# A change to a kernel

A Trainium2 kernel in raw Bass. Each change is traced through the code before it is run; then its result is given, and at the end why.

## The inputs

From the reference program:

~~~python
kernel_name = 'mk_adaln_attn_ffn_d1_seqx_r8_2bda4a'
~~~

The reference program's inputs, by name, type and shape:

~~~text
x: float32 [64, 32, 512]
cond_128: float32 [64, 128]
fside_S_0: float32 [32]
L0_cond_W0: float32 [128, 128]
L0_cond_b0: float32 [128]
L0_cond_W1: float32 [128, 128]
L0_cond_b1: float32 [128]
L0_cond_W2: float32 [128, 8]
L0_cond_b2: float32 [8]
L0_cond_weight: float32 [8, 32, 32, 1]
L0_cond_bias_k: float32 [8, 32]
L0_attn_Wq: float32 [512, 4096]
L0_attn_bq: float32 [4096]
L0_attn_Wk: float32 [512, 4096]
L0_attn_bk: float32 [4096]
L0_attn_Wv: float32 [512, 4096]
L0_attn_bv: float32 [4096]
L0_attn_Wo: float32 [4096, 512]
L0_attn_bo: float32 [512]
L0_attn_gq: float32 [4096]
L0_attn_gk: float32 [4096]
L0_cond2_weight: float32 [32, 8, 9]
L0_cond2_c_weight: float32 [32, 128]
L0_ffn_qweight_t: int8 [512, 512]
L0_ffn_wscale: float32 [512]
L0_ffn_bias: float32 [512]
~~~

## The kernel

This version passes the check below.

~~~python
from contextlib import ExitStack
import numpy as np
import concourse.bass as bass
from concourse import mybir
BATCH, SEQ, DM = 64, 32, 512
ROWS = BATCH * SEQ
P = 128
QUADS = P // SEQ
GROUPS = ROWS // P
HALVES = 2
HG = GROUPS // HALVES
HROWS = HG * P
CHUNK = 512
CHUNKS = HROWS // CHUNK
HEADS, HD = 32, 128
INNER = HEADS * HD
KT = DM // P
PAIRS = HEADS // 2
PIECE = 2 * KT * HD
VN = 4 * HD
NEXP = 8
CD = 128
TAPS, TPAR = 9, 4
TSETS = -(-TAPS // TPAR)
PAD = TAPS // 2
XW = DM + 2 * PAD
EPS = 1e-6
SCALE = float(HD) ** -0.5
QMAX = 127.0
ROUND = 1.5 * 2.0 ** 23
PACK = {}
_at = 0
for _name, _n in (("cT", BATCH), ("cTq", BATCH), ("w0", HD), ("w1", HD), ("b0", 1), ("b1", 1), ("w2", NEXP),
                  ("b2", NEXP), ("mix", SEQ * NEXP), ("kb", SEQ), ("kbl", SEQ),
                  ("sign", 1), ("pick", NEXP), ("ccw", SEQ), ("fside", 1), ("convw", TSETS * SEQ),
                  ("bq", HEADS), ("bk", HEADS), ("bv", HEADS), ("gq", HEADS), ("gk", HEADS)):
    PACK[_name] = slice(_at, _at + _n)
    _at += _n
PACK_COLS = _at
UNITS = PAIRS * HG
PROJ = 4 * HEADS
PIECES = HEADS + 2 * PAIRS
VTILES = HEADS // 4 * HG
def program(nc, x, pack, rowc, wqk, wvo, qw, out):
    f32, f32r, bf16 = mybir.dt.float32, mybir.dt.float32r, mybir.dt.bfloat16
    i8, i32 = mybir.dt.int8, mybir.dt.int32
    ACT = mybir.ActivationFunctionType
    ALU = mybir.AluOpType
    AX = mybir.AxisListType.X
    x1d = nc.dram_tensor("x1_scratch", (ROWS, DM), f32).ap()
    ctx = ExitStack()
    with ctx:
        def sb(name, shape, dt, stack=ctx):
            return stack.enter_context(nc.sbuf_tensor(name, shape, dt))
        def sem(name):
            return ctx.enter_context(nc.semaphore(name))
        cst = sb("cst", [P, PACK_COLS], f32)
        rows = sb("rows", [P, 3, DM], f32)
        ones = sb("ones", [P, P], f32)
        hc = sb("hc", [P, 5, HEADS], f32)
        hcur = [sb(f"hcur{i}", [P, 5], f32) for i in range(2)]
        convb = sb("convb", [P, GROUPS], f32)
        att = sb("att", [P, GROUPS, NEXP], f32)
        amt = sb("amt", [P, 2 * GROUPS], f32)
        bvp = [sb(f"bvp{i}", [P, 2], f32) for i in range(2)]
        mixT = sb("mixT", [P, GROUPS, SEQ], f32)
        attd = sb("attd", [P, GROUPS, NEXP], f32)
        atts = sb("atts", [P, GROUPS], f32)
        yacc = sb("yacc", [P, HG, DM], f32)
        def c_(name):
            return cst[:, PACK[name]]
        attn = ExitStack()
        hTh = sb("hTh", [P, KT, HROWS], f32r, attn)
        hTl = sb("hTl", [P, KT, HROWS], f32r, attn)
        sc = sb("sc", [P, HEADS * HG * SEQ], f32, attn)
        xin = sc[:, 0:HG * DM]
        prod = sc[:, HG * DM:HG * DM + 2 * 4 * SEQ * NEXP]
        raw = [sb(f"raw{i}", [P, PIECE], f32, attn) for i in range(2)]
        wv = [sb(f"wv{i}", [P, 2, 2 * PIECE], f32r, attn) for i in range(2)]
        w1h = [wv[1][:, 0, i * PIECE:(i + 1) * PIECE] for i in range(2)]
        w1l = [wv[1][:, 1, i * PIECE:(i + 1) * PIECE] for i in range(2)]
        woh = [sb(f"woh{i}", [P, PIECE], f32r, attn) for i in range(2)]
        wol = [sb(f"wol{i}", [P, PIECE], f32r, attn) for i in range(2)]
        mean = sb("mean", [P, HG * SEQ + HG], f32, attn)
        rr = sb("rr", [P, HG, SEQ], f32, attn)
        bd = sb("bd", [P, HG, P], f32, attn)
        bdb = sb("bdb", [P, HG, P], f32r, attn)
        bsh = sb("bsh", [P, 2, HG, SEQ], f32, attn)
        onesr = sb("onesr", [P, P], f32r, attn)
        phase = ExitStack()
        acc = sb("acc", [P, 2, HROWS], f32, phase)
        qk = [[sb(f"{n}T{i}", [P, HROWS], f32, phase) for i in range(2)] for n in "qk"]
        sq = [sb(f"sq{i}", [P, CHUNK], f32, phase) for i in range(4)]
        phase.close()
        phase = ExitStack()
        gel1 = sb("gel1", [P, BATCH], f32, phase)
        gel2 = sb("gel2", [P, BATCH], f32, phase)
        gw = sb("gw", [P, BATCH, NEXP], f32, phase)
        phase.close()
        phase = ExitStack()
        vt = sb("vt", [P, HG, VN], f32, phase)
        oh = [sb(f"oh{i}", [P, 2, P], f32r, phase) for i in range(2)]
        ol = [sb(f"ol{i}", [P, 2, P], f32r, phase) for i in range(2)]
        pt = [sb(f"pt{i}", [P, 2, HG, P], f32, phase) for i in range(2)]
        sma = sb("sma", [P, 2 * HG, SEQ], f32, phase)
        smb = sb("smb", [P, 2 * HG, SEQ], f32, phase)
        smx = sb("smx", [P, 2 * HG], f32, phase)
        smr = sb("smr", [P, 2 * HG], f32, phase)
        phase.close()
        attn.close()
        ffn = ExitStack()
        SL = 4
        xim = [sb(f"xim{i}", [P, QUADS, XW], f32, ffn) for i in range(SL)]
        xg = [sb(f"xg{i}", [P, DM], f32, ffn) for i in range(SL)]
        qwi = sb("qwi", [P, KT, DM], i8, ffn)
        qwb = sb("qwb", [P, KT, DM], bf16, ffn)
        ident = sb("ident", [P, P], bf16, ffn)
        yc = [sb(f"yc{i}", [P, DM], f32, ffn) for i in range(2)]
        qf = [sb(f"qf{i}", [P, DM], f32, ffn) for i in range(2)]
        qr = [sb(f"qr{i}", [P, DM], f32, ffn) for i in range(2)]
        qb = [sb(f"qb{i}", [P, DM], bf16, ffn) for i in range(2)]
        qT = [sb(f"qTr{i}", [P, KT, P], bf16, ffn) for i in range(2)]
        st = [sb(f"st{i}", [P, 4], f32, ffn) for i in range(SL)]
        zz = [sb(f"zz{i}", [P, DM], f32, ffn) for i in range(2)]
        zo = [sb(f"zo{i}", [P, DM], f32, ffn) for i in range(SL)]
        ffn.close()
        ps = ctx.enter_context(nc.psum_tensor("ps", [P, 8, 512], f32))
        s_cst = sem("s_cst")
        s_rows = sem("s_rows")
        s_x = sem("s_x")
        s_raw = [sem("s_raw0"), sem("s_raw1")]
        s_cut = sem("s_cut")
        s_split = sem("s_split")
        s_init = sem("s_init")
        s_gs = sem("s_gs")
        s_hc = sem("s_hc")
        s_bv = sem("s_bv")
        s_mlp = sem("s_mlp")
        s_gel = sem("s_gel")
        s_rep = sem("s_rep")
        s_att = sem("s_att")
        s_atx = sem("s_atx")
        s_mp = sem("s_mp")
        s_mp1 = sem("s_mp1")
        s_mix = sem("s_mix")
        s_bd = sem("s_bd")
        s_bsh = sem("s_bsh")
        s_bdb = sem("s_bdb")
        s_ht = sem("s_ht")
        s_hth = sem("s_hth")
        s_htl = sem("s_htl")
        s_yi = sem("s_yi")
        s_proj = sem("s_proj")
        s_pev = sem("s_pev")
        s_acc = sem("s_acc")
        s_sc = sem("s_sc")
        s_sev = sem("s_sev")
        s_tot = sem("s_tot")
        s_mean = sem("s_mean")
        s_sqrt = sem("s_sqrt")
        s_sm = sem("s_sm")
        s_exp = sem("s_exp")
        s_pt = sem("s_pt")
        s_v = sem("s_v")
        s_vev = sem("s_vev")
        s_pv = sem("s_pv")
        s_oh = sem("s_oh")
        s_ol = sem("s_ol")
        s_y = sem("s_y")
        s_ya = sem("s_ya")
        s_x1 = sem("s_x1")
        s_qw = sem("s_qw")
        s_fin = sem("s_fin")
        s_qwb = sem("s_qwb")
        s_xim = [sem(f"s_xim{i}") for i in range(SL)]
        s_xg = [sem(f"s_xg{i}") for i in range(SL)]
        s_ptz = sem("s_ptz")
        s_cv = sem("s_cv")
        s_yc = sem("s_yc")
        s_q = sem("s_q")
        s_tr = sem("s_tr")
        s_qT = sem("s_qT")
        s_d = sem("s_d")
        s_xb = sem("s_xb")
        s_z = sem("s_z")
        s_zo = sem("s_zo")
        s_out = [sem(f"s_out{i}") for i in range(SL)]
        VB, Y0, S0, O0 = (0, 1, 6, 7), 2, 4, 4
        def rnd(t):
            return t.bitcast(f32)
        VLEAD = 9
        YLEAD = VLEAD + 1
        FILL, TURN = YLEAD + 2, 4 * HG
        PT = TURN // HG
        TURNS = UNITS // TURN - 1
        def run_units(eng, step):
            for k in range(FILL):
                step(0, k)
            with eng.Fori(0, TURNS) as i:
                for k in range(FILL, FILL + TURN):
                    step(i, k)
            for k in range(FILL, TURN + YLEAD):
                step(TURNS, k)
        def live(i, k):
            return k >= 0 and not (isinstance(i, int) and TURN * i + k >= UNITS)
        def run_groups(eng, step):
            for k in range(2 * SL - 1):
                step(0, k)
            with eng.Fori(0, GROUPS // SL - 2) as i:
                for k in range(2 * SL - 1, 3 * SL - 1):
                    step(i, k)
            for k in range(2 * SL - 1, 3 * SL - 1):
                step(GROUPS // SL - 2, k)
        def there(i, k):
            return k >= 0 and not (isinstance(i, int) and SL * i + k >= GROUPS)
        def products(c):
            n = 4 * SEQ * NEXP
            return prod[:, (c % 2) * n:(c % 2 + 1) * n].rearrange("p (g m e) -> p g m e", g=4, e=NEXP)
        def mix_products(eng, c):
            wide = [P, 4, SEQ, NEXP]
            return eng.tensor_tensor(
                products(c), c_("mix").rearrange("p (o m e) -> p o m e", o=1, e=NEXP).to_broadcast(wide),
                att[:, 4 * c:4 * c + 4, :].rearrange("p g (o e) -> p g o e", o=1).to_broadcast(wide), ALU.mult)
        block = ctx.enter_context(nc.Block())
        @block.sync
        def _(sp):
            sp.dma_start(cst[:], pack).then_inc(s_cst, 16)
            xr = x.rearrange("(h g p) n -> h p g n", h=HALVES, p=P)
            x1r = x1d.rearrange("(h g p) n -> h p g n", h=HALVES, p=P)
            xo = xin.rearrange("p (g n) -> p g n", g=HG)
            for h in range(HALVES):
                if h:
                    sp.wait_ge(s_pt, h * PAIRS)
                sp.dma_start(xo, xr[h]).then_inc(s_x, 16)
                for s in range(2):
                    if h:
                        sp.wait_ge(s_split, h * PIECES + s - 1)
                    sp.dma_start(raw[s][:], wqk[s]).then_inc(s_raw[s], 16)
                if h:
                    sp.wait_ge(s_ya, h * UNITS)
                    sp.dma_start(x1r[h - 1], yacc[:]).then_inc(s_x1, 16)
                with sp.Fori(1, HEADS // 2) as i:
                    for s in range(2):
                        sp.wait_ge(s_split, 2 * i + (h * PIECES + s - 1))
                        sp.dma_start(raw[s][:], wqk[bass.ds(2 * i + s, 1)].rearrange("a p n -> p (a n)")
                                     ).then_inc(s_raw[s], 16)
                with sp.Fori(0, PAIRS) as i:
                    for s in range(2):
                        sp.wait_ge(s_split, 2 * i + (h * PIECES + HEADS + s - 1))
                        sp.dma_start(raw[s][:], wvo[bass.ds(2 * i + s, 1)].rearrange("a p n -> p (a n)")
                                     ).then_inc(s_raw[s], 16)
            chan = x1d.rearrange("(g q i) n -> g i q n", q=QUADS, i=SEQ)
            rowg = x1d.rearrange("(g p) n -> g p n", p=P)
            outg = out.rearrange("(g p) n -> g p n", p=P)
            def load(g, s):
                for t in range(TPAR):
                    sp.dma_start(xim[s][32 * t:32 * t + 32, :, PAD - t:PAD - t + DM],
                                 chan[bass.ds(g, 1)].rearrange("a i q n -> i (a q) n")).then_inc(s_xim[s], 16)
            def rows_in(g, s):
                sp.dma_start(xg[s][:], rowg[bass.ds(g, 1)].rearrange("a p n -> p (a n)")).then_inc(s_xg[s], 16)
            def result(g, s):
                sp.wait_ge(s_zo, g + 1)
                sp.dma_start(outg[bass.ds(g, 1)].rearrange("a p n -> p (a n)"), zo[s][:]).then_inc(s_out[s], 16)
            sp.wait_ge(s_fin, 1)
            sp.wait_ge(s_x1, 16)
            for c in range(CHUNKS):
                for s in range(c * SL // CHUNKS, (c + 1) * SL // CHUNKS):
                    load(s, s)
                sp.wait_ge(s_ya, HALVES * UNITS - HG + (c + 1) * HG // CHUNKS)
                g = slice(c * HG // CHUNKS, (c + 1) * HG // CHUNKS)
                sp.dma_start(x1r[HALVES - 1][:, g], yacc[:, g]).then_inc(s_x1, 16)
            for s in range(SL):
                rows_in(s, s)
            for s in range(SL):
                sp.wait_ge(s_cv, s + 1)
                load(s + SL, s)
            sp.wait_ge(s_x1, 16 * (HALVES - 1 + CHUNKS))
            with sp.Fori(1, GROUPS // SL - 1) as i:
                for s in range(SL):
                    sp.wait_ge(s_cv, SL * i + s + 1)
                    load(SL * i + s + SL, s)
                    result(SL * i + s - SL, s)
                    rows_in(SL * i + s, s)
            for g in range(GROUPS - SL, GROUPS):
                result(g - SL, g % SL)
                rows_in(g, g % SL)
            for g in range(GROUPS - SL, GROUPS):
                result(g, g % SL)
            for s in range(SL):
                sp.wait_ge(s_out[s], 16 * (GROUPS // SL))
        @block.gpsimd
        def _(pool):
            pool.dma_start(rows[:], rowc).then_inc(s_rows, 16)
            nc.gpsimd.memset(ones[:], 1.0).then_inc(s_init, 1)
            nc.gpsimd.memset(bd[:], 0.0).then_inc(s_init, 1)
            nc.gpsimd.memset(rnd(bdb[:]), 0.0).then_inc(s_init, 1)
            nc.gpsimd.memset(rnd(onesr[:]), 1.0).then_inc(s_init, 1)
            def split(h, k, s, n, used, hi, lo):
                if used:
                    pool.wait_ge(*used)
                pool.wait_ge(s_raw[s], 16 * n)
                nc.gpsimd.tensor_tensor(hi, raw[s][:], ones[:, 0:1].to_broadcast([P, PIECE]), ALU.mult
                                        ).then_inc(s_cut, 1)
                pool.wait_ge(s_cut, h * PIECES + k + 1)
                nc.gpsimd.tensor_tensor(lo, raw[s][:], rnd(hi), ALU.subtract).then_inc(s_split, 1)
            pool.wait_ge(s_cst, 16)
            pool.wait_ge(s_att, 6)
            mix_products(nc.gpsimd, 1).then_inc(s_mp1, 1)
            pool.wait_ge(s_init, 4)
            for h in range(HALVES):
                for s in range(2):
                    split(h, s, s, h * (PIECES // 2) + 1, h and (s_v, h * VTILES), w1h[s], w1l[s])
                with pool.Fori(1, HEADS // 2) as i:
                    for s in range(2):
                        split(h, 2 * i + s, s, h * (PIECES // 2) + i + 1, (s_proj, h * PROJ + 8 * i + 4 * (s - 1)),
                              w1h[s], w1l[s])
                def v_weights(n, slot, m, used):
                    c = slice(m * PIECE, (m + 1) * PIECE)
                    split(h, HEADS + 4 * n + 3 + m, 1 - m, h * (PIECES // 2) + HEADS // 2 + 2 * n + 2 + m, used,
                          wv[slot][:, 0, c], wv[slot][:, 1, c])
                def o_weights(i, s, used):
                    piece = 4 * i + 2 + 3 * s
                    split(h, HEADS + piece, s, h * (PIECES // 2) + HEADS // 2 + 2 * i + 2 + s, used,
                          woh[s][:], wol[s][:])
                for m in range(2):
                    c = slice(m * PIECE, (m + 1) * PIECE)
                    split(h, HEADS + m, m, h * (PIECES // 2) + HEADS // 2 + 1, h and (s_v, h * VTILES),
                          wv[0][:, 0, c], wv[0][:, 1, c])
                o_weights(0, 0, h and (s_y, h * UNITS))
                pool.wait_ge(s_sc, h * HEADS + HEADS)
                pool.wait_ge(s_acc, h * PROJ + PROJ)
                for s in range(2):
                    nc.gpsimd.memset(pt[s][:], 0.0).then_inc(s_ptz, 1)
                for m in range(2):
                    v_weights(0, 1, m, (s_proj, (h + 1) * PROJ))
                o_weights(0, 1, h and (s_y, h * UNITS))
                with pool.Fori(0, HEADS // 8 - 1) as j:
                    for n in range(1, 3):
                        i = 2 * j + n
                        o_weights(i, 0, (s_y, h * UNITS + 2 * HG * i - HG))
                        for m in range(2):
                            v_weights(i, (n + 1) % 2, m, (s_v, h * VTILES + HG * i))
                        o_weights(i, 1, (s_y, h * UNITS + 2 * HG * i))
                for s in range(2):
                    split(h, PIECES - 2 + s, s, (h + 1) * (PIECES // 2),
                          (s_y, h * UNITS + HG * (PAIRS - 3 + s)), woh[s][:], wol[s][:])
            pool.wait_ge(s_v, HALVES * VTILES)
            pool.wait_ge(s_pt, HALVES * PAIRS)
            nc.gpsimd.memset(ident[:], 0.0).then_inc(s_init, 1)
            for s in range(SL):
                nc.gpsimd.memset(xim[s][:, :, 0:PAD], 0.0)
                last = nc.gpsimd.memset(xim[s][:, :, DM:XW], 0.0)
            last.then_inc(s_fin, 1)
            pool.wait_ge(s_init, 5)
            nc.gpsimd.affine_select(out=ident[:], in_=ident[:], compare_op=ALU.not_equal, fill=1.0, base=0,
                                    pattern=[[-1, P]], channel_multiplier=1).then_inc(s_fin, 1)
            with pool.Fori(0, GROUPS // SL) as i:
                for s in range(SL):
                    pool.wait_ge(s_xg[s], 16 * i + 16)
                    nc.gpsimd.tensor_tensor(xg[s][:], xg[s][:], rows[:, 2, :], ALU.add).then_inc(s_xb, 1)
        @block.tensor
        def _(pe):
            mm = nc.tensor.matmul
            pe.wait_ge(s_cst, 16)
            mm(ps[:, 4, 0:BATCH], c_("w0"), c_("cT"), start=True, stop=True).then_inc(s_mlp, 1)
            for q in range(QUADS):
                last = mm(ps[32 * q:32 * q + 32, 7, 0:GROUPS], c_("ccw"),
                          c_("cTq")[:, q * GROUPS:(q + 1) * GROUPS], start=True, stop=True,
                          tile_position=(0, 32 * q))
            last.then_inc(s_mlp, 1)
            pe.wait_ge(s_gel, 1)
            mm(ps[:, 5, 0:BATCH], c_("w1"), gel1[:], start=True, stop=True).then_inc(s_mlp, 1)
            pe.wait_ge(s_rep, 1)
            pe.wait_ge(s_init, 4)
            for q in range(QUADS):
                last = mm(ps[32 * q:32 * q + 32, 6, 0:GROUPS * NEXP], ones[:, 0:32],
                          gw[:].rearrange("p (g q) e -> p q g e", q=QUADS)[:, q], start=True, stop=True,
                          tile_position=(0, 32 * q))
            last.then_inc(s_mlp, 1)
            def proj(h, i, s, first):
                pe.wait_ge(s_split, h * PIECES + i + 1)
                for m in range(4):
                    if not first:
                        pe.wait_ge(s_pev, h * PROJ + 4 * i + m - 3)
                    elif m < 2:
                        pe.wait_ge(s_htl, h * 2 * KT + (m + 1) * KT + 1 - m)
                    c = m % 2
                    for kt in range(KT):
                        w = slice((m // 2) * KT * HD + kt * HD, (m // 2) * KT * HD + (kt + 1) * HD)
                        for j, (a, b) in enumerate(((w1h, hTh), (w1l, hTh), (w1h, hTl))):
                            last = mm(ps[:, m, :], a[s][:, w], b[:, kt, c * CHUNK:(c + 1) * CHUNK],
                                      start=kt == 0 and j == 0, stop=kt == KT - 1 and j == 2)
                    last.then_inc(s_proj, 1)
            def scores(h, i, s, first):
                pe.wait_ge(s_pev, h * PROJ + 4 * i + 4)
                if not first:
                    pe.wait_ge(s_sev, h * HEADS + i - 1)
                for g in range(HG):
                    for q in range(QUADS):
                        r = slice(g * P + 32 * q, g * P + 32 * q + 32)
                        last = mm(ps[32 * q:32 * q + 32, S0 + s, g * SEQ:(g + 1) * SEQ], qk[0][s][:, r],
                                  qk[1][s][:, r], start=True, stop=True, tile_position=(0, 32 * q))
                last.then_inc(s_sc, 1)
            for h in range(HALVES):
                pe.wait_ge(s_x, 16 * h + 16)
                if h:
                    pe.wait_ge(s_vev, h * VTILES)
                def biased(t):
                    if t == 0:
                        pe.wait_ge(s_bdb, h + 1)
                    c = t // KT
                    mm(ps[:, VB[t % 4], :], onesr[:], bdb[:, 4 * c:4 * c + 4, :].rearrange("p g r -> p (g r)"),
                       start=False, stop=True).then_inc(s_ht, 1)
                for t in range(2 * KT):
                    c, kt = t // KT, t % KT
                    if kt == 0:
                        pe.wait_ge(s_bd, CHUNKS * h + c + 1)
                    if t >= 4:
                        pe.wait_ge(s_htl, h * 2 * KT + t - 3)
                    for g in range(4):
                        mm(ps[:, VB[t % 4], g * P:(g + 1) * P],
                           xin[:, (4 * c + g) * DM + kt * P:(4 * c + g) * DM + (kt + 1) * P],
                           bd[:, 4 * c + g, :], start=g == 0, stop=False)
                    if t >= 2:
                        biased(t - 2)
                biased(2 * KT - 2)
                biased(2 * KT - 1)
                if h:
                    pe.wait_ge(s_ya, h * UNITS)
                    pe.wait_ge(s_ol, h * UNITS)
                proj(h, 0, 0, True)
                proj(h, 1, 1, False)
                scores(h, 0, 0, True)
                proj(h, 2, 0, False)
                scores(h, 1, 1, True)
                with pe.Fori(0, HEADS // 4 - 1) as i:
                    for n in range(2, 6):
                        proj(h, 4 * i + n + 1, (n + 1) % 2, False)
                        scores(h, 4 * i + n, n % 2, False)
                proj(h, HEADS - 1, 1, False)
                scores(h, HEADS - 2, 0, False)
                scores(h, HEADS - 1, 1, False)
                pe.wait_ge(s_acc, h * PROJ + PROJ)
                for c in range(CHUNKS):
                    pe.wait_ge(s_sev, h * HEADS + HEADS - 1 + c)
                    mm(ps[:, S0 + c, :], ones[:], acc[:, 1, c * CHUNK:(c + 1) * CHUNK], start=True, stop=True)
                for g in range(HG):
                    last = mm(ps[:, 3, g:g + 1], acc[:, 0, g * P:(g + 1) * P], ones[:, 0:1], start=True, stop=True)
                last.then_inc(s_tot, 1)
                def step(i, k):
                    if live(i, k):
                        n, g, four = k // 2, k // 2 % HG, k // (2 * HG)
                        if k == 0:
                            pe.wait_ge(s_split, h * PIECES + HEADS + 2)
                        elif k % (2 * HG) == 0:
                            pe.wait_ge(s_split, h * PIECES + HEADS + 8 * i + 4 * four + 1)
                        if k >= 8 and k % 2 == 0:
                            pe.wait_ge(s_vev, h * VTILES + TURN // 2 * i + n - 3)
                        for kt in (0, 1) if k % 2 == 0 else (2, 3):
                            c = slice(kt * VN, (kt + 1) * VN)
                            for j, (a, b) in enumerate(((hTh, 0), (hTl, 0), (hTh, 1))):
                                last = mm(ps[:, VB[n % 4], :], a[:, kt, g * P:(g + 1) * P], wv[four % 2][:, b, c],
                                          start=kt == 0 and j == 0, stop=kt == KT - 1 and j == 2)
                        if k % 2:
                            last.then_inc(s_v, 1)
                    u = k - VLEAD
                    if live(i, u):
                        s, g = (u // HG) % 2, u % HG
                        pe.wait_ge(s_vev, h * VTILES + TURN // 2 * i + HG * (u // (2 * HG)) + g + 1)
                        if u >= 2:
                            pe.wait_ge(s_ol, h * UNITS + TURN * i + u - 1)
                        if g == 0:
                            pe.wait_ge(s_pt, h * PAIRS + PT * i + u // HG + 1)
                        for hh in range(2):
                            last = mm(ps[:, O0 + u % 2, hh * P:(hh + 1) * P], vt[:, g, (2 * s + hh) * HD:(2 * s + hh + 1) * HD],
                                      pt[s][:, hh, g, :], start=True, stop=True)
                        last.then_inc(s_pv, 1)
                    u = k - YLEAD
                    if live(i, u):
                        s, g = (u // HG) % 2, u % HG
                        if g == 0:
                            n = u // HG
                            last = isinstance(i, int) and PT * i + n == PAIRS - 1
                            pe.wait_ge(s_split, (h + 1) * PIECES if last else
                                       h * PIECES + HEADS + 8 * i + 2 * n + 3 + n % 2)
                        pe.wait_ge(s_ol, h * UNITS + TURN * i + u + 1)
                        if u >= 2:
                            pe.wait_ge(s_ya, h * UNITS + TURN * i + u - 1)
                        for hh in range(2):
                            for j, (a, b) in enumerate(((oh, woh), (ol, woh), (oh, wol))):
                                last = mm(ps[:, Y0 + u % 2, :], a[u % 2][:, hh, :],
                                          b[s][:, hh * DM:(hh + 1) * DM], start=hh == 0 and j == 0,
                                          stop=hh == 1 and j == 2)
                        last.then_inc(s_y, 1)
                run_units(pe, step)
            def group(i, k):
                if there(i, k):
                    n = SL * i + k
                    pe.wait_ge(s_xim[k % SL], 64 * i + 64 * (k // SL) + 64)
                    if k >= SL:
                        pe.wait_ge(s_yc, n - 3)
                    for t in range(TSETS):
                        for q in range(QUADS):
                            last = mm(ps[32 * q:32 * q + 32, k % SL, :],
                                      c_("convw")[:, t * SEQ:(t + 1) * SEQ],
                                      xim[k % SL][:, q, t * TPAR:t * TPAR + DM], start=t == 0,
                                      stop=t == TSETS - 1, tile_position=(0, 32 * q))
                    last.then_inc(s_cv, 1)
                v = k - 2
                if there(i, v):
                    pe.wait_ge(s_q, 6 * SL * i + 6 * v + 6)
                    if v >= 2:
                        pe.wait_ge(s_qT, SL * i + v - 1)
                    else:
                        pe.wait_ge(s_fin, 2)
                    for kt in range(KT):
                        last = nc.tensor.transpose(ps[:, 4 + v % 2, 0:256].bitcast(bf16)[:, kt * P:(kt + 1) * P],
                                                   qb[v % 2][:, kt * P:(kt + 1) * P], ident[:])
                    last.then_inc(s_tr, 1)
                w = k - 3
                if there(i, w):
                    pe.wait_ge(s_qT, SL * i + w + 1)
                    if w >= 2:
                        pe.wait_ge(s_z, SL * i + w - 1)
                    elif w == 0:
                        pe.wait_ge(s_qwb, 1)
                    for kt in range(KT):
                        last = mm(ps[:, 6 + w % 2, :], qT[w % 2][:, kt, :], qwb[:, kt, :], start=kt == 0,
                                  stop=kt == KT - 1)
                    last.then_inc(s_d, 1)
            pe.wait_ge(s_ya, HALVES * UNITS)
            pe.wait_ge(s_vev, HALVES * VTILES)
            run_groups(pe, group)
        @block.scalar
        def _(act):
            fn = nc.scalar.activation
            act.wait_ge(s_mlp, 1)
            fn(gel1[:], ps[:, 4, 0:BATCH], ACT.Gelu, bias=c_("b0")).then_inc(s_gel, 1)
            act.wait_ge(s_mlp, 3)
            fn(gel2[:], ps[:, 5, 0:BATCH], ACT.Gelu, bias=c_("b1")).then_inc(s_gel, 1)
            act.wait_ge(s_att, 3)
            fn(att[:], att[:], ACT.Exp).then_inc(s_atx, 1)
            def blocks(h):
                act.wait_ge(s_init, 4)
                if h:
                    act.wait_ge(s_ht, h * 2 * KT)
                for c in range(CHUNKS):
                    act.wait_ge(s_mix, CHUNKS * h + c + 1)
                    for q in range(QUADS):
                        r = slice(32 * q, 32 * q + 32)
                        last = fn(bd[r, 4 * c:4 * c + 4, r], mixT[r, h * HG + 4 * c:h * HG + 4 * c + 4, :], ACT.Copy)
                    last.then_inc(s_bd, 1)
            blocks(0)
            for h in range(HALVES):
                for t in range(2 * KT):
                    act.wait_ge(s_ht, h * 2 * KT + t + 1)
                    fn(hTh[:, t % KT, (t // KT) * CHUNK:(t // KT + 1) * CHUNK], ps[:, VB[t % 4], :], ACT.Copy
                       ).then_inc(s_hth, 1)
                def evac(i, s, j, first):
                    n = 2 * i + s
                    fn(hcur[s][:], hc[:, :, bass.ds(n, 1)].rearrange("p a o -> p (a o)"), ACT.Copy).then_inc(s_hc, 1)
                    act.wait_ge(s_hc, h * HEADS + n + 1)
                    bq, bk, _, g, gb = (hcur[s][:, j:j + 1] for j in range(5))
                    for m in range(4):
                        c = slice((m % 2) * CHUNK, (m % 2 + 1) * CHUNK)
                        act.wait_ge(s_proj, h * PROJ + 4 * n + m + 1)
                        if not first:
                            act.wait_ge(s_acc, h * PROJ + 4 * n + m - 3)
                        fn(sq[m][:], ps[:, m, :], ACT.Square, bias=bq if m < 2 else bk)
                        if j and m == 0:
                            act.wait_ge(s_sc, h * HEADS + n - 1)
                        if m < 2:
                            fn(qk[0][s][:, c], ps[:, m, :], ACT.Identity, bias=gb, scale=g).then_inc(s_pev, 1)
                        else:
                            fn(qk[1][s][:, c], ps[:, m, :], ACT.Identity, bias=bk).then_inc(s_pev, 1)
                act.wait_ge(s_gs, 2)
                evac(0, 0, 0, True)
                evac(0, 1, 0, False)
                with act.Fori(1, HEADS // 2) as i:
                    evac(i, 0, 1, False)
                    evac(i, 1, 1, False)
                act.wait_ge(s_mean, 3 * h + 2)
                fn(mean[:], mean[:], ACT.Sqrt).then_inc(s_sqrt, 1)
                def exps(i, n):
                    act.wait_ge(s_sm, h * 6 * PAIRS + 6 * PT * i + 6 * n + 3)
                    fn(smb[:], sma[:], ACT.Exp).then_inc(s_exp, 1)
                exps(0, 0)
                if h + 1 < HALVES:
                    blocks(h + 1)
                def step(i, k):
                    if k % 2 == 0 and live(i, k - 2):
                        n = (k - 2) // 2
                        act.wait_ge(s_v, h * VTILES + TURN // 2 * i + n + 1)
                        if n >= HG:
                            act.wait_ge(s_pv, h * UNITS + TURN * i + 2 * HG * (n // HG - 1) + HG + n % HG + 1)
                        fn(vt[:, n % HG, :], ps[:, VB[n % 4], :], ACT.Copy).then_inc(s_vev, 1)
                    if live(i, k) and k % HG == 7 and live(i, k + HG):
                        exps(i, k // HG + 1)
                    u = k - VLEAD
                    if live(i, u):
                        s = (u // HG) % 2
                        if u % HG == 0:
                            fn(bvp[s][:], hc[:, 2, bass.ds(2 * PT * i + 2 * (u // HG), 2)], ACT.Copy).then_inc(s_bv, 1)
                            act.wait_ge(s_bv, h * PAIRS + PT * i + u // HG + 1)
                        act.wait_ge(s_pv, h * UNITS + TURN * i + u + 1)
                        if u >= 2:
                            act.wait_ge(s_y, h * UNITS + TURN * i + u - 1)
                        for hh in range(2):
                            last = fn(oh[u % 2][:, hh, :], ps[:, O0 + u % 2, hh * P:(hh + 1) * P], ACT.Identity,
                                      bias=bvp[s][:, hh:hh + 1])
                        last.then_inc(s_oh, 1)
                run_units(act, step)
            act.wait_ge(s_ya, HALVES * UNITS)
            act.dma_start(qwi[:].rearrange("p k n -> p (k n)").bitcast(i32), qw).then_inc(s_qw, 16)
            def group(i, k):
                if k == 2:
                    act.wait_ge(s_qw, 16)
                    fn(qwb[:], qwi[:], ACT.Copy).then_inc(s_qwb, 1)
                if there(i, k):
                    n = SL * i + k
                    act.wait_ge(s_cst, 16)
                    act.wait_ge(s_cv, n + 1)
                    if k >= 2:
                        act.wait_ge(s_q, 6 * n - 6)
                    fn(yc[k % 2][:], ps[:, k % SL, :], ACT.Identity, bias=convb[:, bass.ds(n, 1)]
                       ).then_inc(s_yc, 1)
                v = k - 2
                if there(i, v):
                    act.wait_ge(s_tr, SL * i + v + 1)
                    if v >= 2:
                        act.wait_ge(s_d, SL * i + v - 1)
                    fn(qT[v % 2][:].rearrange("p k r -> p (k r)"), ps[:, 4 + v % 2, 0:256].bitcast(bf16),
                       ACT.Copy).then_inc(s_qT, 1)
            run_groups(act, group)
        @block.vector
        def _(dve):
            tt, ts, stt = nc.vector.tensor_tensor, nc.vector.tensor_scalar, nc.vector.scalar_tensor_tensor
            red = nc.vector.tensor_reduce
            dve.wait_ge(s_cst, 16)
            nc.vector.tensor_copy(hc[:, 0:3, :].rearrange("p a n -> p (a n)"),
                                  cst[:, PACK["bq"].start:PACK["bv"].stop])
            tt(hc[:, 3, :], c_("gq"), c_("gk"), ALU.mult).then_inc(s_gs, 1)
            dve.wait_ge(s_gs, 1)
            tt(hc[:, 4, :], hc[:, 3, :], c_("bq"), ALU.mult).then_inc(s_gs, 1)
            dve.wait_ge(s_mlp, 2)
            ts(convb[:], ps[:, 7, 0:GROUPS], c_("fside"), None, ALU.add)
            dve.wait_ge(s_gel, 2)
            tt(gw[:], gel2[:].rearrange("p (b o) -> p b o", o=1).to_broadcast([P, BATCH, NEXP]),
               c_("w2").rearrange("p (o e) -> p o e", o=1).to_broadcast([P, BATCH, NEXP]), ALU.mult
               ).then_inc(s_rep, 1)
            a3 = amt[:, 0:GROUPS].rearrange("p (g o) -> p g o", o=1).to_broadcast([P, GROUPS, NEXP])
            r3 = amt[:, GROUPS:].rearrange("p (g o) -> p g o", o=1).to_broadcast([P, GROUPS, NEXP])
            dve.wait_ge(s_mlp, 4)
            tt(att[:], ps[:, 6, 0:GROUPS * NEXP].rearrange("p (g e) -> p g e", e=NEXP),
               c_("b2").rearrange("p (o e) -> p o e", o=1).to_broadcast([P, GROUPS, NEXP]), ALU.add
               ).then_inc(s_att, 1)
            dve.wait_ge(s_att, 1)
            red(amt[:, 0:GROUPS], att[:], AX, ALU.max).then_inc(s_att, 1)
            dve.wait_ge(s_att, 2)
            tt(att[:], att[:], a3, ALU.subtract).then_inc(s_att, 1)
            dve.wait_ge(s_atx, 1)
            red(amt[:, GROUPS:], att[:], AX, ALU.add).then_inc(s_att, 1)
            dve.wait_ge(s_att, 4)
            nc.vector.reciprocal(amt[:, GROUPS:], amt[:, GROUPS:]).then_inc(s_att, 1)
            dve.wait_ge(s_att, 5)
            tt(att[:], att[:], r3, ALU.mult).then_inc(s_att, 1)
            dve.wait_ge(s_att, 6)
            def mixing(c):
                if c == 1:
                    dve.wait_ge(s_mp1, 1)
                else:
                    if c:
                        dve.wait_ge(s_mix, c)
                    mix_products(nc.vector, c).then_inc(s_mp, 1)
                    dve.wait_ge(s_mp, max(1, c))
                red(mixT[:, 4 * c:4 * c + 4, :], products(c), AX, ALU.add).then_inc(s_mix, 1)
            def biases(h):
                if h:
                    dve.wait_ge(s_ht, h * 2 * KT)
                    dve.wait_ge(s_bdb, h)
                share = atts[:, h * HG:(h + 1) * HG].rearrange("p (g o) -> p g o", o=1).to_broadcast([P, HG, SEQ])
                for n, w in enumerate(("kb", "kbl")):
                    last = tt(bsh[:, n], share,
                              c_(w).rearrange("p (o i) -> p o i", o=1).to_broadcast([P, HG, SEQ]), ALU.mult)
                last.then_inc(s_bsh, 1)
                dve.wait_ge(s_bsh, 2 * h + 1)
                for q in range(QUADS):
                    r = slice(32 * q, 32 * q + 32)
                    last = ts(bdb[r, :, r], bsh[r, 0], 1.0, None, ALU.mult)
                last.then_inc(s_bsh, 1)
                dve.wait_ge(s_bsh, 2 * h + 2)
                for q in range(QUADS):
                    r = slice(32 * q, 32 * q + 32)
                    last = stt(bdb[r, :, r], rnd(bdb[r, :, r]), c_("sign")[r], bsh[r, 1], ALU.mult, ALU.add)
                last.then_inc(s_bdb, 1)
            mixing(0)
            tt(attd[:], att[:], c_("pick").rearrange("p (o e) -> p o e", o=1).to_broadcast([P, GROUPS, NEXP]),
               ALU.mult).then_inc(s_att, 1)
            dve.wait_ge(s_att, 7)
            red(atts[:], attd[:], AX, ALU.add).then_inc(s_att, 1)
            dve.wait_ge(s_att, 8)
            dve.wait_ge(s_init, 4)
            biases(0)
            mixing(1)
            dve.wait_ge(s_rows, 16)
            for h in range(HALVES):
                for t in range(2 * KT):
                    dve.wait_ge(s_hth, h * 2 * KT + t + 1)
                    d = (slice(None), t % KT, slice((t // KT) * CHUNK, (t // KT + 1) * CHUNK))
                    tt(hTl[d], ps[:, VB[t % 4], :], rnd(hTh[d]), ALU.subtract).then_inc(s_htl, 1)
                if h:
                    dve.wait_ge(s_x1, 16 * h)
                dve.wait_ge(s_x, 16 * h + 16)
                tt(yacc[:], xin.rearrange("p (g n) -> p g n", g=HG),
                   rows[:, 0:1, :].to_broadcast([P, HG, DM]), ALU.add).then_inc(s_yi, 1)
                if h == 0:
                    biases(1)
                    for c in range(CHUNKS, HALVES * CHUNKS):
                        mixing(c)
                def squares(n, first):
                    for m in range(4):
                        a = acc[:, m // 2, (m % 2) * CHUNK:(m % 2 + 1) * CHUNK]
                        dve.wait_ge(s_pev, h * PROJ + 4 * n + m + 1)
                        if first:
                            nc.vector.tensor_copy(a, sq[m][:]).then_inc(s_acc, 1)
                        else:
                            dve.wait_ge(s_acc, h * PROJ + 4 * n + m - 3)
                            tt(a, a, sq[m][:], ALU.add).then_inc(s_acc, 1)
                def score_out(n, s):
                    dve.wait_ge(s_sc, h * HEADS + n + 1)
                    ts(sc[:, bass.ds(n * HG * SEQ, HG * SEQ)], ps[:, S0 + s, 0:HG * SEQ], 1.0, None, ALU.mult
                       ).then_inc(s_sev, 1)
                squares(0, True)
                with dve.Fori(0, HEADS // 2 - 1) as i:
                    squares(2 * i + 1, False)
                    score_out(2 * i, 0)
                    squares(2 * i + 2, False)
                    score_out(2 * i + 1, 1)
                squares(HEADS - 1, False)
                score_out(HEADS - 2, 0)
                score_out(HEADS - 1, 1)
                dve.wait_ge(s_tot, h + 1)
                mk = mean[:, 0:HG * SEQ].rearrange("p (g j) -> p g j", j=SEQ)
                for c in range(CHUNKS):
                    for q in range(QUADS):
                        r = slice(32 * q, 32 * q + 32)
                        ts(mk[r, 4 * c:4 * c + 4, :],
                           ps[r, S0 + c, :].rearrange("p (g r) -> p g r", g=4)[:, :, r],
                           1.0 / INNER, EPS, ALU.mult, ALU.add)
                ts(mean[:, HG * SEQ:], ps[:, 3, 0:HG], 1.0 / INNER, EPS, ALU.mult, ALU.add).then_inc(s_mean, 1)
                dve.wait_ge(s_mean, 3 * h + 1)
                nc.vector.reciprocal(mean[:], mean[:]).then_inc(s_mean, 1)
                dve.wait_ge(s_sqrt, h + 1)
                stt(rr[:], mk, SCALE,
                    mean[:, HG * SEQ:].rearrange("p (g o) -> p g o", o=1).to_broadcast([P, HG, SEQ]),
                    ALU.mult, ALU.mult).then_inc(s_mean, 1)
                dve.wait_ge(s_mean, 3 * h + 3)
                def softmax(i, n, part):
                    b = h * 6 * PAIRS + 6 * PT * i + 6 * n
                    wide = [P, 2 * HG, SEQ]
                    if part == 0:
                        if h or n:
                            dve.wait_ge(s_pt, h * PAIRS + PT * i + n)
                        tt(sma[:].rearrange("p (a g) j -> p a (g j)", a=2),
                           sc[:, bass.ds((PT * i + n) * 2 * HG * SEQ, 2 * HG * SEQ)
                              ].rearrange("p (a m) -> p a m", a=2),
                           rr[:].rearrange("p (o g) j -> p o (g j)", o=1).to_broadcast([P, 2, HG * SEQ]), ALU.mult
                           ).then_inc(s_sm, 1)
                    elif part == 1:
                        dve.wait_ge(s_sm, b + 1)
                        red(smx[:], sma[:], AX, ALU.max).then_inc(s_sm, 1)
                    elif part == 2:
                        dve.wait_ge(s_sm, b + 2)
                        tt(sma[:], sma[:], smx[:].rearrange("p (g o) -> p g o", o=1).to_broadcast(wide),
                           ALU.subtract).then_inc(s_sm, 1)
                    elif part == 4:
                        dve.wait_ge(s_exp, h * PAIRS + PT * i + n + 1)
                        red(smr[:], smb[:], AX, ALU.add).then_inc(s_sm, 1)
                    elif part == 5:
                        dve.wait_ge(s_sm, b + 4)
                        nc.vector.reciprocal(smr[:], smr[:]).then_inc(s_sm, 1)
                        dve.wait_ge(s_sm, b + 5)
                        tt(sma[:], smb[:], smr[:].rearrange("p (g o) -> p g o", o=1).to_broadcast(wide),
                           ALU.mult).then_inc(s_sm, 1)
                    elif part == 6:
                        dve.wait_ge(s_sm, b + 6)
                        if n < 2:
                            dve.wait_ge(s_ptz, 2 * h + 2)
                        for q in range(QUADS):
                            r = slice(32 * q, 32 * q + 32)
                            last = nc.vector.transpose(pt[n % 2][r, :, :, r].rearrange("p a g i -> p (a g) i"),
                                                       sma[r, :, :])
                        last.then_inc(s_pt, 1)
                for part in range(7):
                    softmax(0, 0, part)
                def step(i, k):
                    u = k - VLEAD
                    if live(i, u):
                        dve.wait_ge(s_oh, h * UNITS + TURN * i + u + 1)
                        for hh in range(2):
                            last = stt(ol[u % 2][:, hh, :], ps[:, O0 + u % 2, hh * P:(hh + 1) * P],
                                       c_("bv")[:, bass.ds(2 * PT * i + 2 * (u // HG) + hh, 1)],
                                       rnd(oh[u % 2][:, hh, :]), ALU.add, ALU.subtract)
                        last.then_inc(s_ol, 1)
                    u = k - YLEAD
                    if live(i, u):
                        dve.wait_ge(s_y, h * UNITS + TURN * i + u + 1)
                        tt(yacc[:, u % HG, :], yacc[:, u % HG, :], ps[:, Y0 + u % 2, :], ALU.add
                           ).then_inc(s_ya, 1)
                    u = k - 4
                    if live(i, u) and live(i, u + HG - u % HG):
                        softmax(i, u // HG + 1, u % HG)
                run_units(dve, step)
            def group(i, k):
                if there(i, k):
                    n = SL * i + k
                    am, guarded, inv, isc = (st[k % SL][:, j:j + 1] for j in range(4))
                    a, b = yc[k % 2], qf[k % 2]
                    dve.wait_ge(s_yc, n + 1)
                    red(am, a[:], AX, ALU.max, apply_absolute_value=True).then_inc(s_q, 1)
                    dve.wait_ge(s_q, 6 * n + 1)
                    ts(guarded, am, 1.0 / QMAX, 1e-12, ALU.mult, ALU.max).then_inc(s_q, 1)
                    ts(isc, am, 1.0 / QMAX, None, ALU.mult)
                    dve.wait_ge(s_q, 6 * n + 2)
                    nc.vector.reciprocal(inv, guarded).then_inc(s_q, 1)
                    dve.wait_ge(s_q, 6 * n + 3)
                    ts(b[:], a[:], inv, QMAX, ALU.mult, ALU.min).then_inc(s_q, 1)
                    dve.wait_ge(s_q, 6 * n + 4)
                    ts(qr[k % 2][:], b[:], -QMAX, ROUND, ALU.max, ALU.add).then_inc(s_q, 1)
                    dve.wait_ge(s_q, 6 * n + 5)
                    if k >= 2:
                        dve.wait_ge(s_tr, n - 1)
                    ts(qb[k % 2][:], qr[k % 2][:], -ROUND, None, ALU.add).then_inc(s_q, 1)
                w = k - 3
                if there(i, w):
                    n = SL * i + w
                    dve.wait_ge(s_d, n + 1)
                    stt(zz[w % 2][:], ps[:, 6 + w % 2, :], st[w % SL][:, 3:4], rows[:, 1, :], ALU.mult, ALU.mult
                        ).then_inc(s_z, 1)
                    dve.wait_ge(s_z, n + 1)
                    dve.wait_ge(s_xb, n + 1)
                    if w >= SL:
                        dve.wait_ge(s_out[w % SL], 16 * i + 16 * (w // SL))
                    tt(zo[w % SL][:], zz[w % 2][:], xg[w % SL][:], ALU.add).then_inc(s_zo, 1)
            run_groups(dve, group)
def kernel(x, cond_128, fside_S_0, L0_cond_W0, L0_cond_b0, L0_cond_W1, L0_cond_b1, L0_cond_W2, L0_cond_b2,
           L0_cond_weight, L0_cond_bias_k, L0_attn_Wq, L0_attn_bq, L0_attn_Wk, L0_attn_bk, L0_attn_Wv, L0_attn_bv,
           L0_attn_Wo, L0_attn_bo, L0_attn_gq, L0_attn_gk, L0_cond2_weight, L0_cond2_c_weight, L0_ffn_qweight_t,
           L0_ffn_wscale, L0_ffn_bias):
    import concourse.bacc as bacc
    from concourse.bass_utils import run_bass_kernel_spmd
    f = np.float32
    a = np.zeros((P, PACK_COLS), f)
    c = np.asarray(cond_128)
    a[:, PACK["cT"]] = c.T
    a[:, PACK["cTq"]] = c.reshape(GROUPS, QUADS, CD).transpose(2, 1, 0).reshape(CD, BATCH)
    a[:, PACK["w0"]] = L0_cond_W0
    a[:, PACK["w1"]] = L0_cond_W1
    a[:, PACK["b0"]] = np.asarray(L0_cond_b0)[:, None]
    a[:, PACK["b1"]] = np.asarray(L0_cond_b1)[:, None]
    a[:, PACK["w2"]] = L0_cond_W2
    a[:, PACK["b2"]] = np.asarray(L0_cond_b2)[None, :]
    mix = np.asarray(L0_cond_weight)[..., 0].transpose(2, 1, 0)
    a[:, PACK["mix"]] = np.tile(mix.reshape(SEQ, -1), (QUADS, 1))
    kb = np.zeros((SEQ, SEQ), f)
    kb[0:NEXP] = np.asarray(L0_cond_bias_k)
    kbl = np.zeros((SEQ, SEQ), f)
    kb[NEXP:2 * NEXP] = kbl[NEXP:2 * NEXP] = kb[0:NEXP]
    a[:, PACK["kb"]] = np.tile(kb, (QUADS, 1))
    a[:, PACK["kbl"]] = np.tile(kbl, (QUADS, 1))
    eye = np.eye(NEXP, dtype=f)
    pick = np.zeros((SEQ, NEXP), f)
    pick[0:2 * NEXP] = np.concatenate([eye, eye])
    a[:, PACK["pick"]] = np.tile(pick, (QUADS, 1))
    sign = np.zeros((SEQ, 1), f)
    sign[0:NEXP], sign[NEXP:2 * NEXP] = 1.0, -1.0
    a[:, PACK["sign"]] = np.tile(sign, (QUADS, 1))
    a[:, PACK["ccw"]] = np.asarray(L0_cond2_c_weight).T
    a[:, PACK["fside"]] = np.tile(np.asarray(fside_S_0), QUADS)[:, None]
    w = np.asarray(L0_cond2_weight)
    per = w.shape[1]
    conv = np.zeros((TPAR, SEQ, TSETS, SEQ), f)
    for t in range(TAPS):
        for o in range(SEQ):
            lo = (o // per) * per
            conv[t % TPAR, lo:lo + per, t // TPAR, o] = w[o, :, t]
    a[:, PACK["convw"]] = conv.reshape(P, -1)
    for n, v in (("bq", L0_attn_bq), ("bk", L0_attn_bk), ("bv", L0_attn_bv), ("gq", L0_attn_gq), ("gk", L0_attn_gk)):
        a[:, PACK[n]] = np.asarray(v).reshape(HEADS, HD).T
    rowc = np.ascontiguousarray(np.broadcast_to(
        np.stack([np.asarray(v) for v in (L0_attn_bo, L0_ffn_wscale, L0_ffn_bias)])[None], (P, 3, DM)))
    wqk = np.stack([np.asarray(v).reshape(KT, P, HEADS, HD).transpose(2, 1, 0, 3) for v in (L0_attn_Wq, L0_attn_Wk)],
                   axis=2).reshape(HEADS, P, PIECE)
    fours = HEADS // 4
    wv = np.asarray(L0_attn_Wv).reshape(2, KT // 2, P, fours, VN).transpose(3, 0, 2, 1, 4).reshape(fours, 2, P, PIECE)
    wo = np.asarray(L0_attn_Wo).reshape(fours, 2, 2, HD, DM).transpose(0, 1, 3, 2, 4).reshape(fours, 2, P, PIECE)
    order = [wv[0, 0], wv[0, 1]]
    for i in range(fours):
        order += [wo[i, 0], *(wv[i + 1] if i + 1 < fours else ()), wo[i, 1]]
    wvo = np.stack(order)
    qw = np.ascontiguousarray(np.asarray(L0_ffn_qweight_t).reshape(KT, P, DM).transpose(1, 0, 2)).view(np.int32)
    arrays = {"x": np.asarray(x).reshape(ROWS, DM), "pack": a, "rowc": rowc, "wqk": wqk, "wvo": wvo,
              "qw": qw.reshape(P, KT * DM // 4)}
    arrays = {k: np.ascontiguousarray(v) for k, v in arrays.items()}
    nc = bacc.Bacc("TRN2", target_bir_lowering=False, num_devices=1)
    aps = [nc.dram_tensor(k, v.shape, mybir.dt.from_np(v.dtype), kind="ExternalInput").ap()
           for k, v in arrays.items()]
    out = nc.dram_tensor("out", (ROWS, DM), mybir.dt.float32, kind="ExternalOutput").ap()
    program(nc, *aps, out)
    r = run_bass_kernel_spmd(nc, [arrays], core_ids=[0])
    return r.results[0]["out"].reshape(BATCH, SEQ, DM)
~~~

## The check

Each version is built for the chip and then run in the instruction-level simulator with its race detector on. The run must end, and the outputs must be finite and agree with the reference within bounds. A version can fail by a data race, a semaphore race, a deadlock, NaN or inf, wrong values, a read of memory that it has not written, or a refusal by the build. The simulator fills memory that was never written with NaN and refuses most reads of bytes that still belong to an earlier tile.

## Change 1, to the kernel above

~~~diff
--- before.py
+++ after.py
@@ -31,8 +31,8 @@
 PACK = {}
 _at = 0
 for _name, _n in (("cT", BATCH), ("cTq", BATCH), ("w0", HD), ("w1", HD), ("b0", 1), ("b1", 1), ("w2", NEXP),
-                  ("b2", NEXP), ("mix", SEQ * NEXP), ("kb", SEQ), ("kbl", SEQ),
-                  ("sign", 1), ("pick", NEXP), ("ccw", SEQ), ("fside", 1), ("convw", TSETS * SEQ),
+                  ("b2", NEXP), ("ccw", SEQ), ("mix", SEQ * NEXP), ("kb", SEQ), ("kbl", SEQ),
+                  ("sign", 1), ("pick", NEXP), ("fside", 1), ("convw", TSETS * SEQ),
                   ("bq", HEADS), ("bk", HEADS), ("bv", HEADS), ("gq", HEADS), ("gk", HEADS)):
     PACK[_name] = slice(_at, _at + _n)
     _at += _n
@@ -149,7 +149,6 @@
         s_ht = sem("s_ht")
         s_hth = sem("s_hth")
         s_htl = sem("s_htl")
-        s_yi = sem("s_yi")
         s_proj = sem("s_proj")
         s_pev = sem("s_pev")
         s_acc = sem("s_acc")
@@ -224,7 +223,9 @@
         block = ctx.enter_context(nc.Block())
         @block.sync
         def _(sp):
-            sp.dma_start(cst[:], pack).then_inc(s_cst, 16)
+            early = PACK["mix"].start
+            sp.dma_start(cst[:, 0:early], pack[:, 0:early]).then_inc(s_cst, 16)
+            sp.dma_start(cst[:, early:], pack[:, early:]).then_inc(s_cst, 16)
             xr = x.rearrange("(h g p) n -> h p g n", h=HALVES, p=P)
             x1r = x1d.rearrange("(h g p) n -> h p g n", h=HALVES, p=P)
             xo = xin.rearrange("p (g n) -> p g n", g=HG)
@@ -303,7 +304,7 @@
                                         ).then_inc(s_cut, 1)
                 pool.wait_ge(s_cut, h * PIECES + k + 1)
                 nc.gpsimd.tensor_tensor(lo, raw[s][:], rnd(hi), ALU.subtract).then_inc(s_split, 1)
-            pool.wait_ge(s_cst, 16)
+            pool.wait_ge(s_cst, 32)
             pool.wait_ge(s_att, 6)
             mix_products(nc.gpsimd, 1).then_inc(s_mp1, 1)
             pool.wait_ge(s_init, 4)
@@ -472,8 +473,9 @@
                         if g == 0:
                             pe.wait_ge(s_pt, h * PAIRS + PT * i + u // HG + 1)
                         for hh in range(2):
-                            last = mm(ps[:, O0 + u % 2, hh * P:(hh + 1) * P], vt[:, g, (2 * s + hh) * HD:(2 * s + hh + 1) * HD],
-                                      pt[s][:, hh, g, :], start=True, stop=True)
+                            d = slice((2 * s + hh) * HD, (2 * s + hh + 1) * HD)
+                            last = mm(ps[:, O0 + u % 2, hh * P:(hh + 1) * P], vt[:, g, d], pt[s][:, hh, g, :],
+                                      start=True, stop=True)
                         last.then_inc(s_pv, 1)
                     u = k - YLEAD
                     if live(i, u):
@@ -600,7 +602,8 @@
                     if live(i, u):
                         s = (u // HG) % 2
                         if u % HG == 0:
-                            fn(bvp[s][:], hc[:, 2, bass.ds(2 * PT * i + 2 * (u // HG), 2)], ACT.Copy).then_inc(s_bv, 1)
+                            fn(bvp[s][:], hc[:, 2, bass.ds(2 * PT * i + 2 * (u // HG), 2)], ACT.Copy
+                               ).then_inc(s_bv, 1)
                             act.wait_ge(s_bv, h * PAIRS + PT * i + u // HG + 1)
                         act.wait_ge(s_pv, h * UNITS + TURN * i + u + 1)
                         if u >= 2:
@@ -618,7 +621,7 @@
                     fn(qwb[:], qwi[:], ACT.Copy).then_inc(s_qwb, 1)
                 if there(i, k):
                     n = SL * i + k
-                    act.wait_ge(s_cst, 16)
+                    act.wait_ge(s_cst, 32)
                     act.wait_ge(s_cv, n + 1)
                     if k >= 2:
                         act.wait_ge(s_q, 6 * n - 6)
@@ -636,7 +639,7 @@
         def _(dve):
             tt, ts, stt = nc.vector.tensor_tensor, nc.vector.tensor_scalar, nc.vector.scalar_tensor_tensor
             red = nc.vector.tensor_reduce
-            dve.wait_ge(s_cst, 16)
+            dve.wait_ge(s_cst, 32)
             nc.vector.tensor_copy(hc[:, 0:3, :].rearrange("p a n -> p (a n)"),
                                   cst[:, PACK["bq"].start:PACK["bv"].stop])
             tt(hc[:, 3, :], c_("gq"), c_("gk"), ALU.mult).then_inc(s_gs, 1)
@@ -712,7 +715,7 @@
                     dve.wait_ge(s_x1, 16 * h)
                 dve.wait_ge(s_x, 16 * h + 16)
                 tt(yacc[:], xin.rearrange("p (g n) -> p g n", g=HG),
-                   rows[:, 0:1, :].to_broadcast([P, HG, DM]), ALU.add).then_inc(s_yi, 1)
+                   rows[:, 0:1, :].to_broadcast([P, HG, DM]), ALU.add)
                 if h == 0:
                     biases(1)
                     for c in range(CHUNKS, HALVES * CHUNKS):
~~~

### Trace

1. The hunks in order.
- `PACK`: `ccw` moves from after `pick` to before `mix`. Column ranges of `cst` change; the total does not.
- `s_yi` is removed. One semaphore fewer.
- sync: one load of `cst` becomes two, split at `early = PACK["mix"].start`. Both add 16 to `s_cst`.
- gpsimd: `s_cst` wait goes from 16 to 32.
- tensor: the PV matmul's slice gets a name `d`.
- scalar: the `bvp` copy is re-wrapped, and the `s_cst` wait in `group` goes from 16 to 32.
- vector: the first `s_cst` wait goes from 16 to 32.
- vector: the `yacc` initialisation loses its increment of `s_yi`.

2. Columns. New order: cT 0–64, cTq 64–128, w0 128–256, w1 256–384, b0 384, b1 385, w2 386–394, b2 394–402, ccw 402–434, mix 434–690, kb 690–722, kbl 722–754, sign 754, pick 755–763, fside 763, convw 764–860, bq 860–892, bk 892–924, bv 924–956, gq 956–988, gk 988–1020. `PACK_COLS` stays 1020. The host fills `a[:, PACK["ccw"]]` by name, so the data follows. `cst[:, PACK["bq"].start:PACK["bv"].stop]` needs bq, bk and bv adjacent: 860–956 is 96 columns, equal to 3 × HEADS for `hc[:, 0:3, :]`. `mix` still holds 256 columns. The layout is consistent.

3. The two loads. `early` is 434. The first writes `cst[:, 0:434]`, the second `cst[:, 434:1020]`, from the same columns of `pack`. The ranges are disjoint, cover all 1020 columns, and each spans 128 partitions, fp32 on both sides. The operands are legal for a plain copy. No byte is left unwritten.

4. Removed `s_yi`. Does any engine wait on it? The printed code names it only in `sem("s_yi")` and in the increment; there is no `wait_ge(s_yi, ...)`. No wait disappears with it. The later `tt(yacc[:, u % HG, :], ...)` is on the same engine, and between them lie many vector instructions with their own semaphore waits, such as `dve.wait_ge(s_mean, 3 * h + 3)`. The deletion moves nothing.

5. PV slice. `d = slice((2 * s + hh) * HD, (2 * s + hh + 1) * HD)`: for s=0, hh=0 it is 0–128; for s=1, hh=1 it is 384–512. This is the same expression as before, and `d` hides no name used in that `step`. The `bvp` copy only has a new line break.

6. Engines waiting for 32. Vector starts with `dve.wait_ge(s_cst, 32)`: both loads add 16, so 32 is reachable and means everything landed. gpsimd and scalar `group` likewise. The sync queue issues both loads first with no wait in front, so none of these can hang.

7. Tensor keeps `pe.wait_ge(s_cst, 16)`, which no hunk touches. Which columns does it read under that wait? `mm(ps[:, 4, 0:BATCH], c_("w0"), c_("cT"), ...)` reads 128–256 and 0–64; the next four read `ccw` 402–434 and `cTq` 64–128; after `s_gel` it reads `w1` 256–384. All are below 434, so the intent is that 16 stands for the first load.

8. Does 16 imply the first load? Both loads are issued back to back by sync, with no wait between them, on one semaphore. The Trainium skill's DMA page says that a DMA's 16 comes as separate +1 writes from up to 16 engines that finish independently, and that with two DMAs in flight on one semaphore a wait can pass before the first has landed because the second's engine completions fill the count. Each load here has 128 partitions as its slowest dimension, so k = 16 for each. A possible value sequence: nine engines finish their share of load one, seven of those also finish load two; `s_cst` is 16, while seven engines' partitions of columns 0–434 are still outstanding. Tensor then starts and reads `w0` there.

9. Could the queue's order close it? The two loads share the sync row, but the same page says completion is not FIFO per issuing engine. On any single engine load one's increment precedes load two's, yet nothing holds engine 0's second increment behind engine 15's first. The line that would be needed, another semaphore or a wait between the loads, is absent. So the wait for 16 can be met by increments of either load: load one's, load two's, or a mixture.

10. Does the kernel elsewhere use such a pattern, so that it would be harmless? `s_xim[s]` takes four loads, but its wait is `64 * i + 64 * (k // SL) + 64`, the sum of the whole set. `s_raw` has one semaphore per slot, and the reload waits on `s_split`. `s_x1` is waited at 16 when only one store was issued, and afterwards at 16 × 3, the full count. So no other wait sits at a partial sum of concurrent loads; the tensor wait is the only one.

11. Downstream readers of early columns. Scalar reads `b0` after `act.wait_ge(s_mlp, 1)`, which derives from tensor's wait and so inherits the weakness. `b1` follows `s_mlp` 3, behind `s_rep`-free work; it too rests only on tensor's 16. Tensor's later reads of `convw` (764–860) come after `pe.wait_ge(s_ya, HALVES * UNITS)`, hence after vector's 32, and are covered.

12. Weighing. The layout, the removed semaphore and the raised waits hold. What remains is `pe.wait_ge(s_cst, 16)` with two unordered loads adding to `s_cst`. The fault is first a semaphore one: different increments can meet the wait. The data race on `cst` (B) is its consequence. The race detector is expected to report the semaphore first; a pass would need it to take the two loads of one queue as completing in order.

Verdict before the run: it fails with a semaphore race (chance of passing: 14 in 100).

### Result

The version failed with a semaphore race.

~~~text
SemaphoreRace: PE (I-785) waits for semaphore $100 s_cst >= 16, which can be met by SP (I-52) (incremented it to 16) and also by SP (I-53) (incremented it to 32): on hardware the wait may pass after either.
~~~

## Trying a fix

Step 8 found it. I-785 is tensor's `pe.wait_ge(s_cst, 16)`; I-52 and I-53 are the two `cst` loads, each adding 16 to `s_cst`. The early load needs a count that the late load cannot fill. Separate semaphores supply this and still let tensor start early.

~~~diff
--- before.py
+++ after.py
@@ -127,4 +127,5 @@
         ps = ctx.enter_context(nc.psum_tensor("ps", [P, 8, 512], f32))
         s_cst = sem("s_cst")
+        s_late = sem("s_late")
         s_rows = sem("s_rows")
         s_x = sem("s_x")
@@ -226,5 +227,5 @@
             early = PACK["mix"].start
             sp.dma_start(cst[:, 0:early], pack[:, 0:early]).then_inc(s_cst, 16)
-            sp.dma_start(cst[:, early:], pack[:, early:]).then_inc(s_cst, 16)
+            sp.dma_start(cst[:, early:], pack[:, early:]).then_inc(s_late, 16)
             xr = x.rearrange("(h g p) n -> h p g n", h=HALVES, p=P)
             x1r = x1d.rearrange("(h g p) n -> h p g n", h=HALVES, p=P)
@@ -305,5 +306,5 @@
                 pool.wait_ge(s_cut, h * PIECES + k + 1)
                 nc.gpsimd.tensor_tensor(lo, raw[s][:], rnd(hi), ALU.subtract).then_inc(s_split, 1)
-            pool.wait_ge(s_cst, 32)
+            pool.wait_ge(s_late, 16)
             pool.wait_ge(s_att, 6)
             mix_products(nc.gpsimd, 1).then_inc(s_mp1, 1)
@@ -622,5 +623,5 @@
                 if there(i, k):
                     n = SL * i + k
-                    act.wait_ge(s_cst, 32)
+                    act.wait_ge(s_late, 16)
                     act.wait_ge(s_cv, n + 1)
                     if k >= 2:
@@ -640,5 +641,5 @@
             tt, ts, stt = nc.vector.tensor_tensor, nc.vector.tensor_scalar, nc.vector.scalar_tensor_tensor
             red = nc.vector.tensor_reduce
-            dve.wait_ge(s_cst, 32)
+            dve.wait_ge(s_late, 16)
             nc.vector.tensor_copy(hc[:, 0:3, :].rearrange("p a n -> p (a n)"),
                                   cst[:, PACK["bq"].start:PACK["bv"].stop])
~~~

Only the early load now adds to `s_cst`, and only the late one to `s_late`, so each wait for 16 has one source. Vector reads `w2` and `b2` after `s_mlp` and `s_gel`, which follow tensor's wait; tensor reads `convw` after vector's `s_ya`. The new semaphore takes the place of `s_yi`, so the count is the original one. The remaining risk is an ordering inherited through another engine that the detector does not follow. Chance of passing: 93 in 100.

The patched version passed the check.

The run confirms that one semaphore per load removes the race, and that the order inherited through `s_mlp`, `s_gel` and `s_ya` is accepted; the patched version was not run on a chip. The patch cures the fault and adds no wait: tensor still starts on the early columns alone. It gives up only the semaphore that removing `s_yi` had saved. No other printed wait needs mending, and no hunk was tested alone.

## Why change 1 failed

The deciding rule is in the Trainium skill's DMA page: the increments of a DMA come from engines that finish independently, so with two DMAs in flight on one semaphore only the full sum shows that the first has landed. Before the change a single load filled `cst`, so the count tensor waited for was the full one. By the skill page a chip could read stale columns; not run.

The trace in hindsight. Step 8 decided it, from the wait that step 7 found unchanged.

Step 9 is false in one phrase, "load one's, load two's, or a mixture". Its own premise is that on each engine load one's increment precedes load two's, so a full 16 from load two makes the total 32. The value 16 is load one's alone or a mixture. The message's naming of both loads stands, since a mixture can end on an increment of the second load.

The result settles that the checker reports the semaphore race; whether it would also report a data race on `cst` is not shown. The patched version showed neither: `s_cst` and `s_late` each count one load at 16.

To carry over. When two DMAs are in flight together on one semaphore, as after one DMA is split, check every wait on it: a value below the sum of both increments does not identify the first load, even when one queue issues both.
